# Writing the repeated stack rows to DRAM in triplicate so that each operand stack is loaded by one or two wide DMAs

A Trainium2 kernel in raw Bass, reviewed for correctness before it was run.

## The reference

~~~python
import numpy as np
import jax
import jax.numpy as jnp
def _softmax(x, axis=-1):
    return jax.nn.softmax(x, axis=axis)
def _gelu(x):
    return jax.nn.gelu(x, approximate=True)
def _silu(x):
    return jax.nn.silu(x)
def _sigmoid(x):
    return jax.nn.sigmoid(x)
def _layernorm(x, axis=-1, eps=1e-05):
    m = jnp.mean(x, axis=axis, keepdims=True)
    v = jnp.var(x, axis=axis, keepdims=True)
    return (x - m) / jnp.sqrt(v + eps)
def _scatter_add(tgt, idx, src, axis=0):
    return tgt.at[idx].add(src)
def _segment_sum(src, seg, n):
    return jax.ops.segment_sum(src, seg, n)
kernel_name = 'mk_seq_postln_d1_jaxref_r8_cfdfb7'
def setup_inputs(seed: int=0):
    np.random.seed(seed)
    _w = jnp.asarray
    def _L0_attn_setup():
        import jax, jax.numpy as jnp
        import numpy as np
        B, T, D, H, NT = (2, 256, 128, 16, 7)
        HD = D // H
        TEMP = 0.5
        key = jax.random.key(seed)
        ks = jax.random.split(key, 6)
        x = jax.random.normal(ks[0], (B, T, D), jnp.float32)
        qkv_w = jax.random.normal(ks[1], (3 * D, D), jnp.float32) / np.sqrt(D)
        out_w = jax.random.normal(ks[2], (D, D), jnp.float32) / np.sqrt(D)
        hex_w = jax.random.normal(ks[3], (6, D), jnp.float32) * 0.02
        q6_w = jax.random.normal(ks[4], (6, D), jnp.float32) * 0.02
        tr = np.zeros((NT, 6, 6), dtype=np.float32)
        for i in range(6):
            tr[i] = np.eye(6)
            tr[i, i, i] = -1.0
        tr[6] = -np.eye(6)
        transforms = jnp.asarray(tr)
        transform_weights = jax.random.normal(ks[5], (H, NT), jnp.float32) * 0.01
        hamming_lambda_logit = jnp.asarray(np.log(0.1 / 0.9), jnp.float32)
        scale_logit = jnp.zeros((), jnp.float32)
        sips_alpha = jnp.ones((1,), jnp.float32)
        sips_beta = jnp.full((1,), np.sqrt(HD), jnp.float32)
        return {'x': x, 'qkv_w': qkv_w, 'out_w': out_w, 'hex_w': hex_w, 'hamming_lambda_logit': hamming_lambda_logit, 'q6_w': q6_w, 'transforms': transforms, 'transform_weights': transform_weights, 'scale_logit': scale_logit, 'sips_alpha': sips_alpha, 'sips_beta': sips_beta}
    _L0_attn_in = _L0_attn_setup()
    def _L0_ffn_setup():
        import jax, jax.numpy as jnp
        import numpy as np
        DIM = 128
        def _reference_tuple_inner(x, W_r, W_k, W_v, mu_r, mu_k):
            B, T, C = x.shape
            x_prev = jnp.concatenate([jnp.zeros((B, 1, C), x.dtype), x[:, :-1, :]], axis=1)
            xr = mu_r * x + (1.0 - mu_r) * x_prev
            xk = mu_k * x + (1.0 - mu_k) * x_prev
            r = jax.nn.sigmoid(jnp.einsum('btc,dc->btd', xr, W_r))
            k = jnp.einsum('btc,dc->btd', xk, W_k)
            k_act = jnp.square(jax.nn.relu(k))
            out = r * jnp.einsum('btc,dc->btd', k_act, W_v)
            new_state = x[:, -1, :]
            return (out, new_state)
        key = jax.random.key(seed)
        ks = jax.random.split(key, 6)
        B, T, C = (8, 256, DIM)
        x = jax.random.normal(ks[0], (B, T, C), dtype=jnp.float32)
        s = 1.0 / np.sqrt(C)
        W_r = jax.random.uniform(ks[1], (C, C), jnp.float32, -s, s)
        W_k = jax.random.uniform(ks[2], (C, C), jnp.float32, -s, s)
        W_v = jax.random.uniform(ks[3], (C, C), jnp.float32, -s, s)
        mu_r = jax.random.uniform(ks[4], (C,), jnp.float32)
        mu_k = jax.random.uniform(ks[5], (C,), jnp.float32)
        return {'x': x, 'W_r': W_r, 'W_k': W_k, 'W_v': W_v, 'mu_r': mu_r, 'mu_k': mu_k}
    _L0_ffn_in = _L0_ffn_setup()
    _d = {'L0_attn_x': _L0_attn_in['x'], 'L0_attn_qkv_w': _L0_attn_in['qkv_w'], 'L0_attn_out_w': _L0_attn_in['out_w'], 'L0_attn_hex_w': _L0_attn_in['hex_w'], 'L0_attn_hamming_lambda_logit': _L0_attn_in['hamming_lambda_logit'], 'L0_attn_q6_w': _L0_attn_in['q6_w'], 'L0_attn_transforms': _L0_attn_in['transforms'], 'L0_attn_transform_weights': _L0_attn_in['transform_weights'], 'L0_attn_scale_logit': _L0_attn_in['scale_logit'], 'L0_attn_sips_alpha': _L0_attn_in['sips_alpha'], 'L0_attn_sips_beta': _L0_attn_in['sips_beta'], 'L0_ffn_W_r': _L0_ffn_in['W_r'], 'L0_ffn_W_k': _L0_ffn_in['W_k'], 'L0_ffn_W_v': _L0_ffn_in['W_v'], 'L0_ffn_mu_r': _L0_ffn_in['mu_r'], 'L0_ffn_mu_k': _L0_ffn_in['mu_k']}
    _x0 = _d['L0_attn_x']
    _d['L0_attn_x'] = jax.random.normal(jax.random.fold_in(jax.random.key(seed), 1), (8, 512, 128), dtype=_x0.dtype)
    del _x0
    return _d
def reference(L0_attn_x, L0_attn_qkv_w, L0_attn_out_w, L0_attn_hex_w, L0_attn_hamming_lambda_logit, L0_attn_q6_w, L0_attn_transforms, L0_attn_transform_weights, L0_attn_scale_logit, L0_attn_sips_alpha, L0_attn_sips_beta, L0_ffn_W_r, L0_ffn_W_k, L0_ffn_W_v, L0_ffn_mu_r, L0_ffn_mu_k):
    def _L0_attn_ref(x, qkv_w, out_w, hex_w, hamming_lambda_logit, q6_w, transforms, transform_weights, scale_logit, sips_alpha, sips_beta):
        import jax, jax.numpy as jnp
        import numpy as np
        B, T, D, H, NT = (2, 256, 128, 16, 7)
        HD = D // H
        TEMP = 0.5
        b, t, _ = x.shape
        qkv = (x @ qkv_w.T).reshape(b, t, 3, H, HD)
        q = jnp.transpose(qkv[:, :, 0], (0, 2, 1, 3))
        k = jnp.transpose(qkv[:, :, 1], (0, 2, 1, 3))
        v = jnpp = jnp.transpose(qkv[:, :, 2], (0, 2, 1, 3))
        raw = jnp.einsum('bhid,bhjd->bhij', q, k)
        scores = sips_alpha[0] * jnp.tanh(raw / sips_beta[0])
        soft_bits = jnp.tanh(x @ hex_w.T)
        hamming = jnp.einsum('bid,bjd->bij', soft_bits, soft_bits) / 2.0
        lam = jax.nn.sigmoid(hamming_lambda_logit)
        scores = scores + lam * hamming[:, None, :, :]
        hexc = jnp.tanh(x @ q6_w.T)
        w = jax.nn.softmax(transform_weights / TEMP, axis=-1)
        Mh = jnp.einsum('ht,tde->hde', w, transforms)
        lat = jnp.einsum('bid,hde,bje->bhij', hexc, Mh, hexc) / 6.0
        lat = lat * (jax.nn.sigmoid(scale_logit) * 2.0)
        scores = scores + lat
        causal = jnp.tril(jnp.ones((t, t), bool))
        scores = jnp.where(causal[None, None], scores, -jnp.inf)
        attn = jax.nn.softmax(scores, axis=-1)
        out = jnp.einsum('bhij,bhjd->bhid', attn, v)
        out = jnp.transpose(out, (0, 2, 1, 3)).reshape(b, t, D)
        return out @ out_w.T
    def _L0_ffn_ref(x, W_r, W_k, W_v, mu_r, mu_k):
        import jax, jax.numpy as jnp
        import numpy as np
        DIM = 128
        def _reference_tuple_inner(x, W_r, W_k, W_v, mu_r, mu_k):
            B, T, C = x.shape
            x_prev = jnp.concatenate([jnp.zeros((B, 1, C), x.dtype), x[:, :-1, :]], axis=1)
            xr = mu_r * x + (1.0 - mu_r) * x_prev
            xk = mu_k * x + (1.0 - mu_k) * x_prev
            r = jax.nn.sigmoid(jnp.einsum('btc,dc->btd', xr, W_r))
            k = jnp.einsum('btc,dc->btd', xk, W_k)
            k_act = jnp.square(jax.nn.relu(k))
            out = r * jnp.einsum('btc,dc->btd', k_act, W_v)
            new_state = x[:, -1, :]
            return (out, new_state)
        return _reference_tuple_inner(x, W_r, W_k, W_v, mu_r, mu_k)[0]
    x = L0_attn_x
    x = _layernorm(x + _L0_attn_ref(x, L0_attn_qkv_w, L0_attn_out_w, L0_attn_hex_w, L0_attn_hamming_lambda_logit, L0_attn_q6_w, L0_attn_transforms, L0_attn_transform_weights, L0_attn_scale_logit, L0_attn_sips_alpha, L0_attn_sips_beta), axis=-1)
    x = _layernorm(x + _L0_ffn_ref(x, L0_ffn_W_r, L0_ffn_W_k, L0_ffn_W_v, L0_ffn_mu_r, L0_ffn_mu_k), axis=-1)
    return x
_drawn_inputs = setup_inputs
def setup_inputs(seed=0):
    import zlib
    import numpy as np
    out = dict(_drawn_inputs(seed))
    spreads = {}
    factors = {'L0_attn_hex_w': 42.335,
     'L0_attn_q6_w': 8.0,
     'L0_attn_transforms': 8.0,
     'L0_attn_transform_weights': 27.211,
     'L0_ffn_W_r': 3.172,
     'L0_ffn_mu_r': 6.281}
    for name, (base, spread) in spreads.items():
        noise = np.random.default_rng([zlib.crc32(name.encode()), seed]).standard_normal(out[name].shape)
        drawn = base * np.exp(spread * noise) if base else spread * noise
        out[name] = jnp.asarray(drawn.astype(out[name].dtype))
    for name, factor in factors.items():
        out[name] = (out[name] * factor).astype(out[name].dtype)
    return out
~~~

## The kernel before

This version passed the check below.

Parts that the change does not touch are left out, as marked.

~~~python
from contextlib import ExitStack
import concourse.bass as bass
from concourse import mybir
from concourse.alu_op_type import AluOpType as ALU
ACT = mybir.ActivationFunctionType
AX = mybir.AxisListType
F32 = mybir.dt.float32
BF16 = mybir.dt.bfloat16
DVE0_ONES = 1
DVE0_BETA = 6
DVE0_WEIGHTS = 10
DVE0_TWMAX = 12
DVE0_TW = 17
DVE0_TWT = 18
DVE0_LATTICE = 19
DVE0_ABS = 20
DVE0_SHIFT = 30
DVE0_END = 37
P = 128
LEVELS = 3
LN_EPS = 1e-5
SAFE_SCORE = 75.0
TEMP = 0.5
QUADS = 4
PAIRS_PER_QUAD = 5
PAIRS = QUADS * PAIRS_PER_QUAD
LAST_OF_GROUP = [1, 1, 3, 3, 4]
PAIR_BUFFERS = 10
PSUM_PAIRS = 3
BIAS_LAG = 1
EXP_LAG = 3
VALUES_STEPS = [6, 7, 7, 9, 11, 11, 12, 13, 14, 15, 16, 18, 19, 19, 19, 20, 20, 24, 25, 25]
Q, K, J, G = range(4)
PREP_UNITS = {0: ["xT"], 2: ["q"], 3: ["k"], 5: ["F"], 7: ["G"], 9: ["v"]}
POST_UNITS = {1: ["oT0"], 6: ["oT1"], 8: ["aT"], 10: ["y"], 14: ["x1T"], 16: ["kk"], 17: ["rr"], 18: ["kv"]}
AHEAD_FIRST = [2, 3, 4, 7, 9, 18]
ACT_UNITS = {"F", "kk", "rr"}
# ... lines 38 to 43 left out
class Side:
    def __init__(self, batches):
        self.last = batches - 1
        self.prologue = self.first = period_uses(False, True)
        self.steady = period_uses(True, True)
        self.end = self.epilogue = period_uses(True, False)
    def uses(self, b):
        if not isinstance(b, int):
            return self.steady
        return {-1: self.prologue, 0: self.first, self.last: self.end,
                self.last + 1: self.epilogue}.get(b, self.steady)
    @staticmethod
    def of(uses, act):
        return sum((u in ACT_UNITS) == act for u in uses)
    def start(self, b, act):
        if isinstance(b, int) and b < 1:
            return 0 if b < 0 else self.of(self.prologue, act)
        if isinstance(b, int) and b > self.last:
            return self.start(self.last, act) + self.of(self.end, act)
        return (b - 1) * self.of(self.steady, act) + self.of(self.prologue + self.first, act)
    def through(self, b, use):
        act = use in ACT_UNITS
# ... lines 66 to 77 left out
def build(nc, x, qkv_w, out_w, hex_w, lam_logit, q6_w, transforms, transform_weights, scale_logit,
          alpha, beta, w_r, w_k, w_v, mu_r, mu_k, out):
    B, T, D = x.shape
    H, NT = transform_weights.shape
    NB = hex_w.shape[0]
    HD = D // H
    JB = T // P
    assert D == P and H == 4 * QUADS and JB == 4 and B % 2 == 0
    QK_ROWS = LEVELS * LEVELS * HD
    LAT_ROWS = LEVELS * LEVELS * NB
    SHIFT_ROW = 2 * LAT_ROWS
    BIAS_ROWS = SHIFT_ROW + LEVELS
    HEX_J, HEX_I = 32, 96
    NP = HD * 2
    side_units = Side(B)
    with ExitStack() as ctx:
        def sb(name, shape, dt=F32):
            return ctx.enter_context(nc.sbuf_tensor(name, shape, dt))
        def sem(name):
            return ctx.enter_context(nc.semaphore(name))
        raw = ctx.enter_context(nc.psum_tensor("raw", [P, PSUM_PAIRS, 1024], F32))
        side_bank = ctx.enter_context(nc.psum_tensor("side_bank", [P, 512], F32))
        sums = ctx.enter_context(nc.psum_tensor("sums", [P, 512], F32))
# ... lines 101 to 114 left out
        mu_prev = sb("mu_prev", [P, 2])
        tr_sb = sb("tr_sb", [NT, NB * NB])
        tw = sb("tw", [H, NT])
        tw_max = sb("tw_max", [H, 1])
        tw_exp = sb("tw_exp", [H, NT])
        tw_sum = sb("tw_sum", [H, 1])
        tw_inv = sb("tw_inv", [H, 1])
        twT = sb("twT", [NT, H])
        lat_abs = sb("lat_abs", [NB, H])
        shift_col = sb("shift_col", [P, LEVELS, 1], BF16)
        shift_f = sb("shift_f", [P, 2])
        minus_half = sb("minus_half", [P, JB])
        q_stack = [sb(f"q_stack{n}", [QK_ROWS, H * T], BF16) for n in range(2)]
        k_stack = [sb(f"k_stack{n}", [QK_ROWS, H * T], BF16) for n in range(2)]
        i_stack = [sb(f"i_stack{n}", [BIAS_ROWS, H * T], BF16) for n in range(2)]
        j_stack = [sb(f"j_stack{n}", [BIAS_ROWS, T], BF16) for n in range(2)]
        values = [sb(f"values{n}", [P, JB, H, 32]) for n in range(2)]
        probs = sb("probs", [P, PAIR_BUFFERS, 2, T])
        w_nat = probs[:, 9].rearrange("p u (n c) -> p (u n) c", c=P)
        wo_perm = probs[:, 8, 0, 0:P]
        ones = probs[:, 8, 1, :]
        ones_rows = probs[0:H, 7].rearrange("p u i -> p (u i)").bitcast(BF16)[:, 0:LEVELS * T]
        shift_row = probs[0:1, 6].rearrange("p u i -> p (u i)").bitcast(BF16)[:, 0:LEVELS * T] \
            .rearrange("p (l i) -> p l i", l=LEVELS)
        x_nat = sb("x_nat", [P, JB, D])
        xT = sb("xT", [P, T])
        feats = sb("feats", [P, T])
        whole = sb("whole", [P, 4, T])
        parts = sb("parts", [P, 4, LEVELS, T], BF16)
        x_res = sb("x_res", [P, JB, D])
        sums_sb = sb("sums_sb", [P, 2, T])
        den_inv = sb("den_inv", [P, 2, JB, H // 2])
        attnT = sb("attnT", [P, T])
        res = sb("res", [P, JB, D])
        bn = sb("bn", [P, JB, 6])
        mean_var = sb("mean_var", [P, JB, 2])
        var_eps = sb("var_eps", [P, JB])
        rstd = sb("rstd", [P, JB])
        x1 = sb("x1", [P, JB, D])
        attn = x1
        x1T = sb("x1T", [P, 1 + T])
        gated = sb("gated", [P, JB, D])
        k_act = sb("k_act", [P, T])
        r_tanh = sb("r_tanh", [P, JB, D])
        final = sb("final", [P, JB, D])
        scratch = nc.dram_tensor("scratch", [3, LEVELS, P, T], BF16, kind="Internal").ap()
        lattice_i = nc.dram_tensor("lattice_i", [LEVELS, NB * H, T], BF16, kind="Internal").ap()
        hamming_i = nc.dram_tensor("hamming_i", [LEVELS, NB, T], BF16, kind="Internal").ap()
        ones_dram = nc.dram_tensor("ones_dram", [H, LEVELS * T], BF16, kind="Internal").ap()
        s_w, s_wf, s_w_late = sem("w_in"), sem("feature_w_in"), sem("late_w_in")
        s_beta, s_small, s_ident, s_zero = sem("beta_in"), sem("small_in"), sem("ident_made"), sem("zeroed")
        s_wT = sem("w_transposed")
        s_pool0 = sem("pool_setup")
        s_tanhs, s_twexp = sem("logit_tanhs"), sem("tw_exp_made")
        s_dve0 = sem("dve_setup")
        s_twT, s_lat, s_bound = sem("tw_transposed"), sem("lattice_product"), sem("bound_product")
        s_consts = sem("consts_made")
        s_ones_d, s_const_rows = sem("ones_in_dram"), sem("const_rows_in")
        raw_ready = sem("raw_ready")
        tanh_done = sem("tanh_done")
        bias_ready = sem("bias_ready")
        scores_done = sem("scores_done")
        exp_done = sem("exp_done")
        mask_done = sem("mask_done")
        pv_done = sem("pv_done")
        sums_read = sem("sums_read")
        dve_unit = sem("dve_unit")
        act_unit = sem("act_unit")
        dve_freed = sem("dve_freed")
        act_freed = sem("act_freed")
        x_in = sem("x_in")
        hi_done, mid_done = sem("hi_done"), sem("mid_done")
        rest_done, lo_done = sem("rest_done"), sem("lo_done")
        SCR_DMAS = [1, 1, 1, 2]
        scr_in = [sem(f"scratch_in{n}") for n in range(4)]
        STACK_DMAS = [LEVELS, LEVELS * LEVELS, 2, 2 * LEVELS]
        stack_in = [sem(f"stack_in{n}") for n in range(4)]
        first_qk, first_g, second_in = sem("first_qk_in"), sem("first_g_in"), sem("second_in")
        xres_in = sem("xres_in")
        den_done, attn_done = sem("den_done"), sem("attn_done")
        res_done = sem("res_done")
        bn_done, aggr_done = sem("bn_done"), sem("aggr_done")
        eps_done, rstd_done = sem("eps_done"), sem("rstd_done")
        centred = sem("centred")
        norm_done = sem("norm_done")
        kact_done = sem("kact_done")
        gate_done = sem("gate_done")
        stored = sem("stored")
        TAIL = ("first_sums_T", "den", "attn_first", "sums", "sums_T", "attn", "attn_T", "attn_T_out", "y", "res",
                "bn", "aggr", "rstd", "x1", "x1_T", "x1_T_out", "kk", "rr", "relu", "kact", "sig", "kv", "gated",
                "res2", "bn2", "aggr2", "rstd2", "final")
        tail = {name: sem(f"tail_{name}") for name in TAIL}
        HALVES = [(range(2 * n, 2 * n + 2), slice(2 * n, 2 * n + 2), slice(2 * n * P, (2 * n + 2) * P)) for n in range(2)]
        def tail_bank(stage, half):
            s = {"sums_T": 0, "attn_T": 1, "y": 2, "x1_T": 0, "kk": 1, "rr": 2, "kv": 0}[stage]
            return raw[:, s, 512 * half:512 * (half + 1)]
        passed = sem("passed")
        block = ctx.enter_context(nc.Block())
        def side_place(b, use):
            if isinstance(b, int) and b < 0 and use in ("q", "k"):
                u = "qk".index(use)
                return raw[:, 2, 512 * u:512 * (u + 1)]
            return side_bank[:]
        def pair_units(t):
            quad, p = divmod(t, PAIRS_PER_QUAD)
            if p < 2:
                return [[(4 * quad + r, 0, 0, T)] for r in (2 * p, 2 * p + 1)]
            if p < 4:
                return [[(4 * quad + r, 1, 0, 3 * P), (4 * quad + r, 3, 3 * P, P)] for r in (2 * p - 4, 2 * p - 3)]
            return [[(4 * quad + r, 2, (r % 2) * 2 * P, 2 * P) for r in (2 * u, 2 * u + 1)] for u in range(2)]
        def last_of_group(t):
            quad, p = divmod(t, PAIRS_PER_QUAD)
            return quad * PAIRS_PER_QUAD + LAST_OF_GROUP[p]
        def pair_probs(t):
            return probs[:, t % PAIR_BUFFERS]
        def lagged(b, t, lag):
            return (b, t - lag) if t >= lag else (b - 1, t - lag + PAIRS)
        def stand_alone(eng):
            eng.sem_inc(passed, 1)
        @block.sync
        def _(sp):
            sp.dma_start(x_nat[:], x[0].rearrange("(n p) c -> p n c", p=P)).then_inc(x_in, 16)
            sp.dma_start(w_nat[:, 0:3, :], qkv_w.rearrange("(t p) c -> p t c", p=P)).then_inc(s_w, 16)
            sp.wait_ge(s_zero, 1)
            for at, w in ((0, q6_w), (HEX_J, hex_w)):
                sp.dma_start(w_nat[at:at + LEVELS * NB, 7, :],
                             w.unsqueeze(0).broadcast_to([LEVELS, NB, D])).then_inc(s_wf, 16)
            sp.dma_start(w_nat[HEX_I:HEX_I + NB, 7, :], hex_w).then_inc(s_wf, 16)
            sp.dma_start(scal[:, 3:4], beta.partition_broadcast(P)).then_inc(s_beta, 16)
            for n, s in enumerate((lam_logit, scale_logit, alpha)):
                sp.dma_start(scal[:, n:n + 1], s.partition_broadcast(P)).then_inc(s_small, 16)
            sp.dma_start(tw[:], transform_weights).then_inc(s_small, 16)
            sp.dma_start(tr_sb[:], transforms.rearrange("t d e -> t (d e)")).then_inc(s_small, 16)
            sp.wait_ge(s_dve0, DVE0_ONES)
            sp.dma_start(ones_dram, ones_rows).then_inc(s_ones_d, 16)
            for n, w in enumerate((out_w, w_r, w_k, w_v)):
                sp.dma_start(w_nat[:, 3 + n, :], w).then_inc(s_w_late, 16)
            sp.dma_start(mu[:, 0:1], mu_r.rearrange("(p a) -> p a", a=1)).then_inc(s_w_late, 16)
            sp.dma_start(mu[:, 1:2], mu_k.rearrange("(p a) -> p a", a=1)).then_inc(s_w_late, 16)
            sp.wait_ge(s_ones_d, 16)
            for n in range(2):
                sp.dma_start(i_stack[n][SHIFT_ROW:BIAS_ROWS, :],
                             ones_dram.rearrange("h (l i) -> l h i", l=LEVELS)).then_inc(s_const_rows, 16)
            def to_dram(kind):
                done = scr_in[kind]
                if kind == G:
                    sp.dma_start(lattice_i.rearrange("l p i -> p l i"), parts[0:NB * H, G]).then_inc(done, 16)
                    sp.dma_start(hamming_i.rearrange("l p i -> p l i"),
                                 parts[HEX_I:HEX_I + NB, G]).then_inc(done, 16)
                else:
                    sp.dma_start(scratch[kind].rearrange("l p i -> p l i"), parts[:, kind]).then_inc(done, 16)
            def load_stack(kind, par, ready, heads=(0, H)):
                first, n = heads[0] * T, (heads[1] - heads[0]) * T
                if kind == Q:
                    src = scratch[Q].rearrange("l (d h) i -> (l d) (h i)", h=H)[:, first:first + n]
                    for copy in range(LEVELS):
                        r = copy * LEVELS * HD
                        sp.dma_start(q_stack[par][r:r + LEVELS * HD, first:first + n], src).then_inc(ready, 16)
                if kind == K:
                    for level in range(LEVELS):
                        src = scratch[K, level].rearrange("(d h) i -> d (h i)", h=H)[:, first:first + n]
                        for copy in range(LEVELS):
                            r = (level * LEVELS + copy) * HD
                            sp.dma_start(k_stack[par][r:r + HD, first:first + n], src).then_inc(ready, 16)
                if kind == J:
                    for at, row in ((0, 0), (LAT_ROWS, HEX_J)):
                        sp.dma_start(j_stack[par][at:at + LAT_ROWS, :],
                                     scratch[J][:, row:row + LEVELS * NB, :]).then_inc(ready, 16)
                if kind == G:
                    lattice = lattice_i.rearrange("l (e h) i -> (l e) (h i)", h=H)[:, first:first + n]
                    hamming = hamming_i.rearrange("l e i -> (l e) i").unsqueeze(1) \
                        .broadcast_to([LEVELS * NB, n // T, T])
                    for copy in range(LEVELS):
                        r = copy * LEVELS * NB
                        sp.dma_start(i_stack[par][r:r + LEVELS * NB, first:first + n], lattice).then_inc(ready, 16)
                        sp.dma_start(i_stack[par][LAT_ROWS + r:LAT_ROWS + r + LEVELS * NB, first:first + n].rearrange(
                                         "e (h i) -> e h i", i=T), hamming).then_inc(ready, 16)
            def stacks(n, par):
                if isinstance(n, int) and n == 1:
                    sp.wait_ge(first_qk, 16 * (STACK_DMAS[Q] + STACK_DMAS[K]))
                    sp.wait_ge(first_g, 16 * STACK_DMAS[G])
                    sp.wait_ge(second_in, 16 * (STACK_DMAS[Q] + STACK_DMAS[K] + STACK_DMAS[G]))
                for kind in (Q, K):
                    sp.wait_ge(lo_done, 4 * n + kind + 1)
                    stand_alone(sp)
                    sp.wait_ge(stack_in[kind], 16 * STACK_DMAS[kind] * n)
                    to_dram(kind)
                if not (isinstance(n, int) and n < 2):
                    sp.wait_ge(raw_ready, PAIRS * (n - 1))
                    stand_alone(sp)
                    sp.wait_ge(bias_ready, PAIRS * (n - 1))
                for kind in (Q, K):
                    sp.wait_ge(scr_in[kind], 16 * SCR_DMAS[kind] * (n + 1))
                    load_stack(kind, par, stack_in[kind])
                for kind in (J, G):
                    sp.wait_ge(lo_done, 4 * n + kind + 1)
                    stand_alone(sp)
                    sp.wait_ge(stack_in[kind], 16 * STACK_DMAS[kind] * n)
                    to_dram(kind)
                    sp.wait_ge(scr_in[kind], 16 * SCR_DMAS[kind] * (n + 1))
                    load_stack(kind, par, stack_in[kind])
            def first_stacks():
                for kind in (Q, K):
                    sp.wait_ge(lo_done, kind + 1)
                    to_dram(kind)
                for kind in (Q, K):
                    sp.wait_ge(scr_in[kind], 16)
                    load_stack(kind, 0, first_qk, (0, 4))
                for kind in (J, G):
                    sp.wait_ge(lo_done, kind + 1)
                    to_dram(kind)
                sp.wait_ge(scr_in[J], 16)
                load_stack(J, 0, stack_in[J])
                sp.wait_ge(scr_in[G], 16 * SCR_DMAS[G])
                load_stack(G, 0, first_g, (0, 4))
                sp.wait_ge(s_consts, 1)
                for n in range(2):
                    sp.dma_start(j_stack[n][SHIFT_ROW:BIAS_ROWS, :], shift_row).then_inc(s_const_rows, 16)
                for kind in (Q, K, G):
                    load_stack(kind, 0, second_in, (4, 8))
                for kind in (Q, K, G):
                    load_stack(kind, 0, stack_in[kind], (8, H))
# ... lines 337 to 365 left out
        def _(pe):
            def mm(o, lhsT, rhs, start=True, stop=True, **kw):
                return nc.tensor.matmul(o, lhsT, rhs, start=start, stop=stop, **kw)
            def scores(b, par, t):
                first = isinstance(b, int) and b == 0
                if first and t == 0:
                    pe.wait_ge(first_qk, 16 * (STACK_DMAS[Q] + STACK_DMAS[K]))
                elif first and t == PAIRS_PER_QUAD:
                    pe.wait_ge(second_in, 16 * (STACK_DMAS[Q] + STACK_DMAS[K] + STACK_DMAS[G]))
                elif t == (2 * PAIRS_PER_QUAD if first else 0):
                    pe.wait_ge(stack_in[Q], 16 * STACK_DMAS[Q] * (b + 1))
                    pe.wait_ge(stack_in[K], 16 * STACK_DMAS[K] * (b + 1))
                if first and t < PSUM_PAIRS:
                    pe.wait_ge(s_dve0, DVE0_END if t else DVE0_WEIGHTS)
                else:
# ... lines 381 to 383 left out
                for u, bank in enumerate(pair_units(t)):
                    for h, jb, at, n in bank:
                        last = mm(raw[:, t % PSUM_PAIRS, 512 * u + at:512 * u + at + n],
                                  k_stack[par][:, h * T + jb * P:h * T + (jb + 1) * P],
                                  q_stack[par][:, h * T + jb * P:(h + 1) * T])
                last.then_inc(raw_ready, 1)
            def biases(b, par, t):
                first = isinstance(b, int) and b == 0
                if t == 0:
                    pe.wait_ge(stack_in[J], 16 * STACK_DMAS[J] * (b + 1))
                if first and t == 0:
                    pe.wait_ge(first_g, 16 * STACK_DMAS[G])
                    pe.wait_ge(s_const_rows, 16 * 4)
                elif t == (2 * PAIRS_PER_QUAD if first else 0):
                    pe.wait_ge(stack_in[G], 16 * STACK_DMAS[G] * (b + 1))
                pe.wait_ge(tanh_done, PAIRS * b + t + 1)
                for u, bank in enumerate(pair_units(t)):
                    for h, jb, at, n in bank:
                        last = mm(raw[:, t % PSUM_PAIRS, 512 * u + at:512 * u + at + n],
                                  j_stack[par][:, jb * P:(jb + 1) * P],
                                  i_stack[par][:, h * T + jb * P:(h + 1) * T])
                last.then_inc(bias_ready, 1)
            def weighted(b, par, t):
# ... lines 407 to 414 left out
                def head(r, a, z):
                    return pair_probs(first_pair + (r // 2 if p < 4 else 0))[:, r % 2 if p < 4 else r // 2, a:z]
                jb, first, cols_of = [
                    (0, 0, lambda r: head(r, 0, T // 2)), (0, T // 2, lambda r: head(r, T // 2, T)),
                    (1, P, lambda r: head(r, 0, 3 * P)), (3, 3 * P, lambda r: head(r, 3 * P, T)),
                    (2, 2 * P, lambda r: head(r, (r % 2) * 2 * P, (r % 2 + 1) * 2 * P))][p]
                for r in range(4):
                    rhs = cols_of(r)
                    last = mm(sums[32 * r:32 * r + 32, first:first + rhs.shape[-1]],
                              values[par][:, jb, 4 * quad + r, :], rhs, start=(s == 0 and p == 0),
                              stop=(s == 1 and p == PAIRS_PER_QUAD - 1), skip_group_check=True)
                last.then_inc(pv_done, 1)
            def four(o, lhsT, rhs):
                for n in range(JB):
                    last = mm(o[:, n * P:(n + 1) * P], lhsT[:, n * P:(n + 1) * P], rhs)
                return last
            def four_transposes(o, src):
                for n in range(JB):
                    last = nc.tensor.transpose(o[:, n * P:(n + 1) * P], src(n), ident[:])
                return last
            def side(b, use):
# ... lines 436 to 438 left out
                if use == "F" and isinstance(b, int) and b < 0:
                    pe.wait_ge(dve_freed, side_units.through(b, "xT"))
                elif before:
                    pe.wait_ge(act_freed if before[0] else dve_freed, before[1])
                done = act_unit if use in ACT_UNITS else dve_unit
                if use == "xT":
                    pe.wait_ge(x_in, 16 * (nx + 1))
                    last = four_transposes(o, lambda n: x_nat[:, n, :])
                elif use in ("q", "k"):
                    pe.wait_ge(dve_freed, side_units.through(b, "xT"))
                    last = mm(o, wqT[:] if use == "q" else wkT[:], xT[:])
                elif use == "F":
                    last = mm(o, w_fT[:], xT[:])
                elif use == "v":
                    last = four(o, xT, wvT[:])
                elif use == "G":
                    pe.wait_ge(act_freed, side_units.through(b, "F"))
                    last = mm(o, lat_map[:], feats[:])
                elif use in ("oT0", "oT1"):
                    k = int(use[-1])
                    pe.wait_ge(sums_read, 2 * pv + 1 + k)
                    last = four_transposes(o, lambda n: sums_sb[:, k, n * P:(n + 1) * P])
                elif use == "aT":
                    pe.wait_ge(dve_freed, side_units.through(b, "oT1"))
                    last = four_transposes(o, lambda n: attn[:, n, :])
                elif use == "y":
                    pe.wait_ge(dve_freed, side_units.through(b, "aT"))
                    last = four(o, attnT, woT[:])
                elif use == "x1T":
                    pe.wait_ge(norm_done, 2 * pv + 1)
                    last = four_transposes(o, lambda n: x1[:, n, :])
                elif use == "kk":
                    pe.wait_ge(dve_freed, side_units.through(b, "x1T"))
                    mm(o, w_k_mix[0][:], x1T[:, 1:1 + T], stop=False)
                    last = mm(o, w_k_mix[1][:], x1T[:, 0:T], start=False)
                elif use == "rr":
                    pe.wait_ge(dve_freed, side_units.through(b, "x1T"))
                    for n in range(JB):
                        mm(o[:, n * P:(n + 1) * P], x1T[:, 1 + n * P:1 + (n + 1) * P], w_r_mix[0][:], stop=False)
                        last = mm(o[:, n * P:(n + 1) * P], x1T[:, n * P:(n + 1) * P], w_r_mix[1][:], start=False)
                elif use == "kv":
                    pe.wait_ge(kact_done, pv + 1)
                    last = four(o, k_act, w_vT[:])
                last.then_inc(done, 1)
            def values_of(b, par, step):
                for t in range(PAIRS):
                    if VALUES_STEPS[t] == step:
                        weighted(b, par, t)
            def period(b, par, post, prep):
                for t in range(PAIRS):
                    def ahead():
                        if t + 1 < PAIRS:
                            scores(b, par, t + 1)
                        elif prep:
                            scores(b + 1, 1 - par, 0)
                    if t >= BIAS_LAG or post:
# ... lines 495 to 505 left out
            def transposed(out, names):
                for n, src in enumerate(names):
                    last = nc.tensor.transpose(out[:, n * P:(n + 1) * P], src, ident[:])
                return last
            pe.wait_ge(s_ident, 1)
# ... lines 511 to 519 left out
            pe.wait_ge(s_dve0, DVE0_TWT)
            for e in range(NB):
                last = mm(raw[0:NB, 1, 512 + e * H:512 + (e + 1) * H],
                          tr_sb[:].rearrange("t (d e) -> t d e", e=NB)[:, :, e], twT[:])
            last.then_inc(s_lat, 1)
            pe.wait_ge(s_dve0, DVE0_LATTICE)
            side(-1, "G")
            pe.wait_ge(s_dve0, DVE0_ABS)
            mm(raw[:, 1, 0:H], ones[0:NB, 0:P], lat_abs[:]).then_inc(s_bound, 1)
            side(-1, "v")
            scores(0, 0, 0)
# ... lines 531 to 538 left out
            for t in range(PAIRS - BIAS_LAG, PAIRS):
                biases(B - 1, 1, t)
            def transposes(o, src, blocks):
                for n in blocks:
                    last = nc.tensor.transpose(o[:, n * P:(n + 1) * P], src(n), ident[:])
                return last
            pe.wait_ge(sums_read, 2 * B - 1)
# ... lines 546 to 584 left out
        def _(act):
# ... lines 586 to 594 left out
            def side(b, use):
# ... lines 596 to 599 left out
                if use == "F":
                    if not early:
                        act.wait_ge(lo_done, 4 * nx)
                    ins = nc.scalar.activation(feats[:], o, ACT.Tanh)
                elif use == "kk":
                    ins = nc.scalar.activation(k_act[:], o, ACT.Relu)
                elif use == "rr":
                    ins = nc.scalar.activation(r_tanh[:].rearrange("p n c -> p (n c)"), o, ACT.Tanh, scale=0.5)
                ins.then_inc(act_freed, 1)
# ... lines 609 to 630 left out
            act.wait_ge(s_dve0, DVE0_SHIFT)
            nc.scalar.activation(shift_row, shift_col[0:1].broadcast_to([1, LEVELS, T]),
                                 ACT.Copy).then_inc(s_consts, 1)
            period(0, 0, False, True)
# ... lines 635 to 657 left out
        def _(pool):
# ... lines 659 to 665 left out
            for n in range(2):
                for s in range(2):
                    v = values[n][:].rearrange("p j (k s r) m -> p (j k) s r m", k=2, s=2)
                    nc.gpsimd.memset(v[:, :, s, :, NP * s + HD], 1.0).then_inc(s_pool0, 1)
            def mask(b, t):
                v, p = pair_probs(t), t % PAIRS_PER_QUAD
# ... lines 672 to 681 left out
            def rest(n, kind):
                pool.wait_ge(hi_done, 4 * n + kind + 1)
                nc.gpsimd.tensor_tensor(whole[:, kind, :], feats[:] if kind == J else whole[:, kind, :],
                                        parts[:, kind, 0, :], ALU.subtract).then_inc(rest_done, 1)
            def lo(n, kind):
                pool.wait_ge(mid_done, 4 * n + kind + 1)
                nc.gpsimd.tensor_tensor(parts[:, kind, 2, :], whole[:, kind, :], parts[:, kind, 1, :],
                                        ALU.subtract).then_inc(lo_done, 1)
            def inv_std(n, which):
# ... lines 691 to 696 left out
            def norm(n, which):
                dst, m = x1 if which == 0 else final, 2 * n + which
                nc.gpsimd.tensor_tensor(dst[:], res[:], mean_var[:, :, 0:1].broadcast_to([P, JB, D]),
                                        ALU.subtract).then_inc(centred, 1)
                pool.wait_ge(rstd_done, m + 1)
                pool.wait_ge(centred, m + 1)
                nc.gpsimd.tensor_tensor(dst[:], dst[:], rstd[:].unsqueeze(2).broadcast_to([P, JB, D]),
                                        ALU.mult).then_inc(norm_done, 1)
            def gated_residual(n):
                pool.wait_ge(dve_freed, side_units.through(n + 1, "kv"))
                nc.gpsimd.tensor_tensor(res[:], gated[:], x1[:], ALU.add).then_inc(gate_done, 1)
            PREP = {3: [(rest, Q), (rest, K)], 4: [(lo, Q)], 6: [(rest, J)], 7: [(lo, K)], 8: [(rest, G)],
                    9: [(lo, J), (lo, G)]}
            POST = {10: [(inv_std, 0)], 11: [(norm, 0)], 18: [(gated_residual,)], 19: [(inv_std, 1), (norm, 1)]}
# ... lines 711 to 729 left out
            norm(B - 2, 1)
            for after, done, m in (("aggr", "rstd", 2 * B - 2), ("aggr2", "rstd2", 2 * B)):
                for half, (_, bs, _) in enumerate(HALVES):
                    pool.wait_ge(tail[after], 2 * (half + 1))
# ... lines 734 to 736 left out
                    nc.gpsimd.tensor_tensor(rstd[:, bs], var_eps[:, bs], minus_half[:, bs],
                                            ALU.pow).then_inc(tail[done], 1)
        @block.vector
        def _(dve):
# ... lines 741 to 768 left out
            def hi(n, kind):
                if kind in (Q, K):
                    dve.wait_ge(dve_freed, side_units.through(n - 1, "qk"[kind]))
                elif kind == G:
                    dve.wait_ge(dve_freed, side_units.through(n - 1, "G"))
                else:
                    dve.wait_ge(act_freed, side_units.through(n - 1, "F"))
                if not (isinstance(n, int) and n == 0):
                    dve.wait_ge(scr_in[kind], 16 * SCR_DMAS[kind] * n)
                v.tensor_copy(parts[:, kind, 0, :], feats[:] if kind == J else whole[:, kind, :]).then_inc(hi_done, 1)
            def mid(n, kind):
                dve.wait_ge(rest_done, 4 * n + kind + 1)
                v.tensor_copy(parts[:, kind, 1, :], whole[:, kind, :]).then_inc(mid_done, 1)
            def values_in(n):
                o = unit(n - 1, "v")
# ... lines 784 to 787 left out
                for s in range(2):
                    dst = values[parity[0]][:].rearrange("p j (k s r) m -> p (j k) s r m", k=2, s=2)
                    src = o.rearrange("p (j s r d) -> p j s r d", s=2, r=4, d=HD)
                    last = v.tensor_copy(dst[:, :, s, :, NP * s:NP * s + HD], src[:, :, s])
                last.then_inc(dve_freed, 1)
            def features_i(n):
# ... lines 794 to 797 left out
            def normalise(n, k):
                o = unit(n + 1, f"oT{k}").rearrange("p (n q m) -> p n q m", n=JB, m=NP)
                v.reciprocal(den_inv[:, k], o[:, :, :, HD]).then_inc(den_done, 1)
                dve.wait_ge(den_done, 2 * n + k + 1)
                dst = attn[:].rearrange("p n (k q d) -> p n k q d", k=2, d=HD)[:, :, k]
                v.tensor_tensor(dst, o[:, :, :, 0:HD],
                                den_inv[:, k].unsqueeze(3).broadcast_to([P, JB, H // 2, HD]),
                                ALU.mult).then_inc(dve_freed, 1)
            def attn_out(n):
# ... lines 807 to 830 left out
            PREP = {0: [(x_out,)], 2: [(projected, Q)], 3: [(projected, K), (hi, Q), (hi, K)], 4: [(mid, Q)],
                    5: [(hi, J)], 7: [(features_i,), (hi, G), (mid, K), (mid, J)],
                    9: [(values_in,), (mid, G)]}
            POST = {1: [(normalise, 0)], 6: [(normalise, 1)], 8: [(attn_out,)],
# ... lines 835 to 849 left out
            def rest_here(kind):
# ... lines 851 to 853 left out
                w = whole[:, kind, :]
                v.tensor_tensor(w, w, parts[:, kind, 0, :], ALU.subtract).then_inc(rest_done, 1)
            def lo_here(kind):
                dve.wait_ge(mid_done, kind + 1)
                if kind:
                    dve.wait_ge(lo_done, kind)
                v.tensor_tensor(parts[:, kind, 2, :], whole[:, kind, :], parts[:, kind, 1, :],
                                ALU.subtract).then_inc(lo_done, 1)
            parity = [0]
# ... lines 863 to 958 left out
            def split_heads(o):
                return o.rearrange("p (n q m) -> p n q m", n=JB, m=NP)
            def divide(k, bs, o, made, done):
                v.reciprocal(den_inv[:, k, bs], o[:, bs, :, HD]).then_inc(tail["den"], 1)
                dve.wait_ge(tail["den"], made)
                dst = attn[:].rearrange("p n (k q d) -> p n k q d", k=2, d=HD)[:, bs, k]
                v.tensor_tensor(dst, o[:, bs, :, 0:HD],
                                den_inv[:, k, bs].unsqueeze(3).broadcast_to([P, bs.stop - bs.start, H // 2, HD]),
                                ALU.mult).then_inc(tail[done], 1)
            def tail_stats(half, blocks, res_name, bn_name, aggr_name):
                dve.wait_ge(tail[res_name], half + 1)
# ... lines 970 to 972 left out
                for n in blocks:
                    v.bn_aggr(mean_var[:, n, :], bn[:, n, :]).then_inc(tail[aggr_name], 1)
            def tail_norm(half, blocks, rstd_name, dst, done):
                dve.wait_ge(tail[rstd_name], half + 1)
                for n in blocks:
                    last = v.tensor_scalar(dst[:, n, :], res[:, n, :], mean_var[:, n, 0:1], rstd[:, n:n + 1],
                                           ALU.subtract, ALU.mult)
                last.then_inc(tail[done], 1)
            dve.wait_ge(tail["first_sums_T"], 1)
            divide(0, slice(0, JB), split_heads(side_bank[:]), 1, "attn_first")
# ... lines 983 to 1009 left out
INPUTS = ["L0_attn_x", "L0_attn_qkv_w", "L0_attn_out_w", "L0_attn_hex_w", "L0_attn_hamming_lambda_logit",
# ... lines 1011 to 1013 left out
def kernel(**inputs):
# ... lines 1015 to 1021 left out
    for name in INPUTS:
# ... lines 1023 to 1025 left out
        args.append(nc.dram_tensor(f"in_{name}", a.shape, types.dt.from_np(a.dtype), kind="ExternalInput").ap())
    shape = inputs["L0_attn_x"].shape
    out = nc.dram_tensor("out", shape, types.dt.float32, kind="ExternalOutput").ap()
# ... lines 1029 to 1031 left out
~~~

## The change

The score and bias matmuls need stacks in which the three bf16 levels of q, k, lattice and hamming rows appear three times in a fixed order. The change moves the replication to the store side: each piece is written three times into DRAM tensors (`q_rows`, `k_rows`, `lattice_i`, `hamming_i`) already laid out in stack order. A stack load then becomes one DMA over 72 partitions for q or k, or two over 54 partitions for the bias stack, in place of many narrow ones. `SCR_DMAS` and `STACK_DMAS` carry the new counts to the waits.

~~~diff
--- before.py
+++ after.py
@@ -156,11 +156,13 @@
         gated = sb("gated", [P, JB, D])
         k_act = sb("k_act", [P, T])
         r_tanh = sb("r_tanh", [P, JB, D])
         final = sb("final", [P, JB, D])
-        scratch = nc.dram_tensor("scratch", [3, LEVELS, P, T], BF16, kind="Internal").ap()
-        lattice_i = nc.dram_tensor("lattice_i", [LEVELS, NB * H, T], BF16, kind="Internal").ap()
-        hamming_i = nc.dram_tensor("hamming_i", [LEVELS, NB, T], BF16, kind="Internal").ap()
+        q_rows = nc.dram_tensor("q_rows", [LEVELS, LEVELS, P, T], BF16, kind="Internal").ap()
+        k_rows = nc.dram_tensor("k_rows", [LEVELS, LEVELS, P, T], BF16, kind="Internal").ap()
+        j_rows = nc.dram_tensor("j_rows", [LEVELS, P, T], BF16, kind="Internal").ap()
+        lattice_i = nc.dram_tensor("lattice_i", [LEVELS, LEVELS, NB * H, T], BF16, kind="Internal").ap()
+        hamming_i = nc.dram_tensor("hamming_i", [LEVELS, LEVELS, NB, T], BF16, kind="Internal").ap()
         ones_dram = nc.dram_tensor("ones_dram", [H, LEVELS * T], BF16, kind="Internal").ap()
         s_w, s_wf, s_w_late = sem("w_in"), sem("feature_w_in"), sem("late_w_in")
         s_beta, s_small, s_ident, s_zero = sem("beta_in"), sem("small_in"), sem("ident_made"), sem("zeroed")
         s_wT = sem("w_transposed")
@@ -184,11 +186,11 @@
         act_freed = sem("act_freed")
         x_in = sem("x_in")
         hi_done, mid_done = sem("hi_done"), sem("mid_done")
         rest_done, lo_done = sem("rest_done"), sem("lo_done")
-        SCR_DMAS = [1, 1, 1, 2]
+        SCR_DMAS = [LEVELS, LEVELS, 1, 2 * LEVELS]
         scr_in = [sem(f"scratch_in{n}") for n in range(4)]
-        STACK_DMAS = [LEVELS, LEVELS * LEVELS, 2, 2 * LEVELS]
+        STACK_DMAS = [1, 1, 2, 2]
         stack_in = [sem(f"stack_in{n}") for n in range(4)]
         first_qk, first_g, second_in = sem("first_qk_in"), sem("first_g_in"), sem("second_in")
         xres_in = sem("xres_in")
         den_done, attn_done = sem("den_done"), sem("attn_done")
@@ -256,40 +258,38 @@
                 sp.dma_start(i_stack[n][SHIFT_ROW:BIAS_ROWS, :],
                              ones_dram.rearrange("h (l i) -> l h i", l=LEVELS)).then_inc(s_const_rows, 16)
             def to_dram(kind):
                 done = scr_in[kind]
-                if kind == G:
-                    sp.dma_start(lattice_i.rearrange("l p i -> p l i"), parts[0:NB * H, G]).then_inc(done, 16)
-                    sp.dma_start(hamming_i.rearrange("l p i -> p l i"),
-                                 parts[HEX_I:HEX_I + NB, G]).then_inc(done, 16)
-                else:
-                    sp.dma_start(scratch[kind].rearrange("l p i -> p l i"), parts[:, kind]).then_inc(done, 16)
+                if kind == J:
+                    sp.dma_start(j_rows.rearrange("l p i -> p l i"), parts[:, J]).then_inc(done, 16)
+                    return
+                for copy in range(LEVELS):
+                    if kind == Q:
+                        sp.dma_start(q_rows[copy].rearrange("l p i -> p l i"), parts[:, Q]).then_inc(done, 16)
+                    elif kind == K:
+                        sp.dma_start(k_rows[:, copy].rearrange("l p i -> p l i"), parts[:, K]).then_inc(done, 16)
+                    else:
+                        sp.dma_start(lattice_i[copy].rearrange("l p i -> p l i"),
+                                     parts[0:NB * H, G]).then_inc(done, 16)
+                        sp.dma_start(hamming_i[copy].rearrange("l p i -> p l i"),
+                                     parts[HEX_I:HEX_I + NB, G]).then_inc(done, 16)
             def load_stack(kind, par, ready, heads=(0, H)):
                 first, n = heads[0] * T, (heads[1] - heads[0]) * T
-                if kind == Q:
-                    src = scratch[Q].rearrange("l (d h) i -> (l d) (h i)", h=H)[:, first:first + n]
-                    for copy in range(LEVELS):
-                        r = copy * LEVELS * HD
-                        sp.dma_start(q_stack[par][r:r + LEVELS * HD, first:first + n], src).then_inc(ready, 16)
-                if kind == K:
-                    for level in range(LEVELS):
-                        src = scratch[K, level].rearrange("(d h) i -> d (h i)", h=H)[:, first:first + n]
-                        for copy in range(LEVELS):
-                            r = (level * LEVELS + copy) * HD
-                            sp.dma_start(k_stack[par][r:r + HD, first:first + n], src).then_inc(ready, 16)
+                if kind in (Q, K):
+                    src = (q_rows if kind == Q else k_rows).rearrange("a b (d h) i -> (a b d) (h i)", h=H)
+                    sp.dma_start((q_stack if kind == Q else k_stack)[par][:, first:first + n],
+                                 src[:, first:first + n]).then_inc(ready, 16)
                 if kind == J:
                     for at, row in ((0, 0), (LAT_ROWS, HEX_J)):
                         sp.dma_start(j_stack[par][at:at + LAT_ROWS, :],
-                                     scratch[J][:, row:row + LEVELS * NB, :]).then_inc(ready, 16)
+                                     j_rows[:, row:row + LEVELS * NB, :]).then_inc(ready, 16)
                 if kind == G:
-                    lattice = lattice_i.rearrange("l (e h) i -> (l e) (h i)", h=H)[:, first:first + n]
-                    hamming = hamming_i.rearrange("l e i -> (l e) i").unsqueeze(1) \
-                        .broadcast_to([LEVELS * NB, n // T, T])
-                    for copy in range(LEVELS):
-                        r = copy * LEVELS * NB
-                        sp.dma_start(i_stack[par][r:r + LEVELS * NB, first:first + n], lattice).then_inc(ready, 16)
-                        sp.dma_start(i_stack[par][LAT_ROWS + r:LAT_ROWS + r + LEVELS * NB, first:first + n].rearrange(
-                                         "e (h i) -> e h i", i=T), hamming).then_inc(ready, 16)
+                    sp.dma_start(i_stack[par][0:LAT_ROWS, first:first + n],
+                                 lattice_i.rearrange("a l (e h) i -> (a l e) (h i)", h=H)[:, first:first + n]
+                                 ).then_inc(ready, 16)
+                    sp.dma_start(i_stack[par][LAT_ROWS:SHIFT_ROW, first:first + n].rearrange("e (h i) -> e h i", i=T),
+                                 hamming_i.rearrange("a l e i -> (a l e) i").unsqueeze(1)
+                                 .broadcast_to([LAT_ROWS, n // T, T])).then_inc(ready, 16)
             def stacks(n, par):
                 if isinstance(n, int) and n == 1:
                     sp.wait_ge(first_qk, 16 * (STACK_DMAS[Q] + STACK_DMAS[K]))
                     sp.wait_ge(first_g, 16 * STACK_DMAS[G])
~~~

## The check

The check is the build for the chip, then a run in the instruction-level simulator with its race detector on. The run must end, and the outputs must be finite and agree with the reference within bounds. The ways it can end:

A. it passes
B. a data race: two accesses to the same memory (SBUF, PSUM or DRAM) that nothing orders, a PSUM bank conflict among them
C. a semaphore race: a wait that different increments can meet, or an increment or clear that is not ordered with a wait and can change what the wait sees
D. deadlock or hang: instructions wait on each other for ever, whether the build finds the cycle, the simulator stops, or the run times out
E. NaN or inf turns up in an output or on the way
F. wrong values: finite, but they differ from the reference by more than the check allows
G. a read of memory that was never written or still holds another tile's data, or an access out of bounds
H. the build refuses the kernel: no space, an operand or instruction that the hardware rules do not allow, or a check of the builder such as low-precision accumulation
I. the chip stops the program with an error

## The review, before the run

**Row order.**
- The old q stack had rows (copy, level, d). `q_rows[copy]` receives `l p i`, and the load flattens `(a b d)` with a = copy and b = level, so the order is the same.
- The old k stack had rows (level, copy, d). `k_rows[:, copy]` puts the level on axis 0, so `(a b d)` matches.
- The flattening is a legal uniform stride. d steps 16·T, b steps 128·T = 8·16·T and a steps three times that, giving 72 rows = `QK_ROWS`.
- The lattice rows are (copy, level, e): 3·3·6 = 54 = `LAT_ROWS`. The hamming rows fill 54 to 108 = `SHIFT_ROW` in the same order.
- The shift rows from 108 are not touched. J keeps its layout in `j_rows`. These points are safe.

**Shapes and dtypes.** Everything is bf16 to bf16 on the SP queue, with no cast. Destinations take partitions from dim 0 only. The hamming source is a zero-stride broadcast `[54, n // T, T]` against the destination view `e h i`. Safe.

**DMA counts.**
- Q and K issue 3 stores each, J issues 1, and G issues 3·2 = 6. `SCR_DMAS = [LEVELS, LEVELS, 1, 2 * LEVELS]` agrees.
- Loads are 1, 1, 2 and 2, so `STACK_DMAS = [1, 1, 2, 2]` agrees.
- `first_qk` gets 2·16 and is waited at 32. `first_g` gets 32 and is waited at 32. `second_in` gets 4·16 and is waited at 64. Safe.

**DRAM reuse (write after read).** `stacks(1)` waits for the full `first_qk`, `first_g` and `second_in`, then `stack_in[kind]` at `16 * STACK_DMAS[kind] * n`, before `to_dram`. Later trips wait for the previous load. Safe.

**Reuse of `parts`.** `hi` waits for `16 * SCR_DMAS[kind] * n`, which is 48 for Q and K at n = 1. All three stores must have read `parts` before it is rewritten. Safe.

**Stores against loads.** In `stacks` the load follows `sp.wait_ge(scr_in[kind], 16 * SCR_DMAS[kind] * (n + 1))`, the full count. `first_stacks` is not in the diff and still reads:

`for kind in (Q, K): sp.wait_ge(scr_in[kind], 16)` and then `load_stack(kind, 0, first_qk, (0, 4))`.

The literal 16 was right when Q and K each had one store. Now `to_dram(Q)` and `to_dram(K)` each issue three stores back to back on one semaphore, which ends at 48. Nothing waits between those stores.

The wait for 16 can be met by any one of the three, or by a mixture of partial increments from several. The load reads all 72 rows, so it needs all three copies. For Q, time spent on the K pieces may hide the problem. For K, the three stores have only just been issued when the wait is reached after Q's load.

Program order on the SP queue does not help. The Trainium skill's DMA page says that two DMAs through the same engine are not ordered, and that two in flight on one semaphore can satisfy a threshold before either has fully landed. The later `second_in` and `(8, H)` loads of Q and K have no stronger wait on `scr_in[Q]` or `scr_in[K]` either.

The neighbouring `wait_ge(scr_in[J], 16)` is still right with one J store. `wait_ge(scr_in[G], 16 * SCR_DMAS[G])` takes the new count of 96. Only the Q and K literal is stale.

**How it shows.** The wait is reached before the load, and three unordered increments can meet its threshold, so a semaphore race is the natural first report. If the detector takes the first store's increment as the one that meets the wait, the report becomes a data race on `q_rows` or `k_rows` between stores 2 and 3 and the load. Without a detector, stale or unwritten DRAM could reach the stacks.

**Hang.** 16 is below 48, so the wait is always met. Numerics do not change when the data has landed.

**Least trusted place.** The Q and K wait in `first_stacks`.

A 3%, B 34%, C 57%, D 1%, E 1%, F 1%, G 2%, H 1%, I 0%

Forecast: C

## The result

The version failed with a semaphore race.

~~~text
SemaphoreRace: SP (I-84) waits for semaphore $135 scratch_in0 >= 16, which can be met by SP (I-76) (incremented it to 16) and also by SP (I-78) (incremented it to 48): on hardware the wait may pass after either.
~~~

## The repair

A later version passed the same check. Against the failing version:

~~~diff
--- before.py
+++ after.py
@@ -312,24 +312,24 @@
                     sp.wait_ge(stack_in[kind], 16 * STACK_DMAS[kind] * n)
                     to_dram(kind)
                     sp.wait_ge(scr_in[kind], 16 * SCR_DMAS[kind] * (n + 1))
                     load_stack(kind, par, stack_in[kind])
             def first_stacks():
                 for kind in (Q, K):
                     sp.wait_ge(lo_done, kind + 1)
                     to_dram(kind)
                 for kind in (Q, K):
-                    sp.wait_ge(scr_in[kind], 16)
+                    sp.wait_ge(scr_in[kind], 16 * SCR_DMAS[kind])
                     load_stack(kind, 0, first_qk, (0, 4))
                 for kind in (J, G):
                     sp.wait_ge(lo_done, kind + 1)
                     to_dram(kind)
-                sp.wait_ge(scr_in[J], 16)
+                sp.wait_ge(scr_in[J], 16 * SCR_DMAS[J])
                 load_stack(J, 0, stack_in[J])
                 sp.wait_ge(scr_in[G], 16 * SCR_DMAS[G])
                 load_stack(G, 0, first_g, (0, 4))
                 sp.wait_ge(s_consts, 1)
                 for n in range(2):
                     sp.dma_start(j_stack[n][SHIFT_ROW:BIAS_ROWS, :], shift_row).then_inc(s_const_rows, 16)
                 for kind in (Q, K, G):
                     load_stack(kind, 0, second_in, (4, 8))
                 for kind in (Q, K, G):
~~~

## Which parts matter

Each of these was run through the same check:

- only the part of the repair at lines 321 to 321 (from `sp.wait_ge(scr_in[kind], 16)`) of the failing version: passed the check
- only the part of the repair at lines 326 to 326 (from `sp.wait_ge(scr_in[J], 16)`) of the failing version: failed with a semaphore race, as before

## Why

The change turned one store each for Q and K into three. In `to_dram`, `for copy in range(LEVELS):` now issues three `sp.dma_start(...)` for Q, each ending in `.then_inc(done, 16)`, and K does the same. `SCR_DMAS` was updated to `[LEVELS, LEVELS, 1, 2 * LEVELS]`. The waits in `stacks` follow it through `16 * SCR_DMAS[kind] * (n + 1)`.

`first_stacks` handles batch 0 by its own code, and its wait for Q and K was a literal: `sp.wait_ge(scr_in[kind], 16)`. That equalled the total when there was one store, and it was not edited.

The arithmetic for Q, whose index is 0 and whose semaphore is therefore `scratch_in0`, is as follows. The three stores take the semaphore from 0 to 16, 32 and 48. No wait stands between them on the SP queue. The wait for 16 comes after all of them and after the K stores, so by then the count may be anything from 0 to 48.

The tool names the two ends of this: I-76 "incremented it to 16" and I-78 "incremented it to 48". Either can release I-84, and nothing orders one before the other. The load behind the wait reads all three copies, because `q_rows` is flattened as `(a b d)` over 72 rows. A wait met by the first store therefore proves at most a third of what the load needs.

The K pass of the loop has the same shape on `scratch_in1`. The message names only `scratch_in0`, and no run shows a report for K alone.

The later loads in `first_stacks`, `load_stack(kind, 0, second_in, (4, 8))` and `load_stack(kind, 0, stack_in[kind], (8, H))`, have no further wait on Q's or K's store semaphore.

The repair that matters is line 321, `sp.wait_ge(scr_in[kind], 16 * SCR_DMAS[kind])`. Run alone it passed. For Q and K it waits for 48, the sum of every store issued so far on that semaphore, so only completion of all three can meet it. It is a cure and not a silencing: the threshold now stands for exactly the data that the load reads. The next stores on these semaphores come from `stacks(1)`, later on the same SP program, so they cannot help meet this wait.

The edit at line 326, `sp.wait_ge(scr_in[J], 16 * SCR_DMAS[J])`, changes no value, since `SCR_DMAS[J]` is 1. Run alone it failed with a semaphore race, as before. It keeps the line in step with the table and no more. The G wait already used `16 * SCR_DMAS[G]`, now 96 for six stores.

The evidence does not settle whether the data loaded would have been wrong in the simulator, because the run reported the race and no comparison of outputs is shown.

## On a chip

It could do harm on a chip: the load of `q_stack` or `k_stack` could start while some of the three copies were still being written, so rows of the stack could hold old DRAM contents and the scores could be wrong without an error. This rests on the Trainium skill's DMA page, "DMA: Bandwidth & Descriptors", which says that DMAs through one engine are not ordered and that two in flight on one semaphore can meet a threshold before the earlier one has fully landed, with stale data observed in one test program; no run of this kernel on a chip is shown.

## The review in hindsight

The review was right in both cause and letter. The deciding step was to leave the changed hunk and check every wait on the semaphores whose counts had changed: "The literal 16 was right when Q and K each had one store", set against "three stores back to back on one semaphore, which ends at 48". It also separated this line from its neighbours, judging the J wait still right with one store and the G wait covered by the table. The runs of parts bear that out: line 321 alone cures, line 326 alone does not.

The choice of C over B also held. It argued that "three unordered increments can meet its threshold", which agrees with what the tool printed, with the increments to 16 and to 48 as the two ends. Leaving 34% on a data race was a fair hedge, since the load does read bytes that stores 2 and 3 write.

## What to carry to other kernels

When a change splits one DMA into several on the same semaphore, search for every wait on that semaphore, including special code for the first trip that the diff does not touch. Compare each threshold with the total issued up to that point: a wait below the total, with the DMAs' increments unordered, can be met by more than one of them. Write thresholds from one table that records the count, so that a literal is not left behind, and check that table against the DMAs the code issues. Issuing the DMAs in order on one queue does not order their completions.
